# A change to a kernel

A Trainium2 kernel in raw Bass. Each change is traced through the code before it is run; then its result is given, and at the end why.

## The inputs

The reference program's inputs, by name, type and shape:

~~~text
L0_attn_x: float32 [8, 512, 128]
L0_attn_wavelengths: float32 [128]
L0_attn_phase_bias: float32 [128]
L0_attn_Wq: float32 [128, 128]
L0_attn_bq: float32 [128]
L0_attn_Wk: float32 [128, 128]
L0_attn_bk: float32 [128]
L0_attn_Wv: float32 [128, 128]
L0_attn_bv: float32 [128]
L0_attn_Wo: float32 [128, 128]
L0_attn_bo: float32 [128]
L0_ffn_gate_w: float32 [8, 128]
L0_ffn_expert_w: float32 [8, 128, 128]
L1_attn_W_in: float32 [128, 512]
L1_attn_K_conv: float32 [4, 1, 256]
L1_attn_b_conv: float32 [256]
L1_attn_W_x: float32 [128, 96]
L1_attn_W_dt: float32 [64, 256]
L1_attn_b_dt: float32 [256]
L1_attn_A_log: float32 [256, 16]
L1_attn_D: float32 [256]
L1_attn_W_out: float32 [256, 128]
L1_attn_b_out: float32 [128]
L1_ffn_sim_matrix: float32 [128, 16]
L1_ffn_gates: float32 [16]
L1_ffn_q_proj: float32 [16, 128, 64]
L1_ffn_k_proj: float32 [16, 128, 64]
L1_ffn_v_proj: float32 [16, 128, 64]
L1_ffn_o_proj: float32 [16, 64, 128]
~~~

## The kernel

This version passes the check below. Parts that the changes do not touch are left out, as marked.

~~~python
from contextlib import ExitStack
import math
import numpy as np
import concourse.bass as bass
from concourse import mybir
F32 = mybir.dt.float32
BF16 = mybir.dt.bfloat16
ALU = mybir.AluOpType
ACT = mybir.ActivationFunctionType
AX = mybir.AxisListType.X
P = 128
NB = 8
L = 512
NT = L // P
E1 = 8
E2 = 16
HD = 64
NS = 16
DI = 256
NH = DI // P
DR = 64
W3 = 96
# ... lines 23 to 29 left out
RING = 4
def seen(count):
    return count + HEAD
PAIRS = E2 // 2
UNIT = E2 + PAIRS
AHEAD = 2
def experts_at(r, b):
    base = 2 * NB * E1 + r * NB * UNIT
    return base + (b * UNIT - PAIRS if b else 0)
def pairs_at(r, b):
    return experts_at(r, b + 1) + (E2 if b < NB - 1 else 0)
def clock_of(i):
    return i if i < E2 else i + PAIRS if i < UNIT * NB - PAIRS else i + UNIT
def unit_at(u):
    b, e = divmod(u, UNIT)
    if e < E2:
# ... lines 46 to 51 stand in the diff
            next(steps)
def by_clock(front, front_at, back, back_at):
    return [(back(b), UNIT * b, back_at) for b in range(NB)] + [(front(b), UNIT * (b - 1), front_at) for b in range(NB)]
GROUP = 4
GT = GROUP * NT
FFN = NB * E1
HALF = GROUP * E1
FFN_CLOCK = range(-HALF, FFN + 4)
def ffn_clock(front, front_at, *more):
    return [(front(G), HALF * (G - 1), front_at) for G in range(NB // GROUP)] + list(more)
def ln_at(g):
    return g - NB * (1 if g < 2 * NB else 2)
UNITS = NH * NS
ALL = NB * UNITS
ON_POOL = ()
HRING = 8
DRING = 6
FRONT7 = {"xT": -8, "rows": -6, "conv0": -4, "dlt": 0, "bcT": 2, "conv1": 8, "z0": 12, "z1": 16, "res0": 20, "res1": 22}
# ... lines 70 to 73 left out
def products(k, pool):
    return sum(on_pool(i) == pool for i in range(k))
def copies_C(s):
    return sum(i % NS in ON_POOL for i in range(s))
# ... lines 78 to 87 left out
def on_clock(front, front_at, back=None, back_at=()):
    return ([(back(b), UNITS * (b + 1), back_at) for b in range(NB)] if back else []) + [(front(b), UNITS * (b - 1), front_at) for b in range(NB)]
def step(steps, slot, at):
    if slot in at:
        next(steps, None)
def finish(steps):
    for _ in steps:
        pass
def overlapped(front, main):
    finish(front(0, 0))
    for b in range(NB):
        main(b, b % 2, front(b + 1, 1 - b % 2) if b + 1 < NB else iter(()))
class Chain:
    def __init__(self, eng, sem):
        self.eng, self.sem, self.done = eng, sem, 0
    def link(self, instruction):
        instruction.then_inc(self.sem, 1)
        self.done += 1
        self.eng.wait_ge(self.sem, self.done)
def macaron(nc, x, wl, phase, WqT, bq, WkT, bk, Wv, bv, WoT, bo, gateT, expT, W_in, K_conv, b_conv, W_x,
            W_dt, b_dt, A_log, D, W_out, b_out, sim, gates, wqkv, wo2, out):
    with ExitStack() as ctx:
# ... lines 110 to 116 left out
        def plain(name):
            return ctx.enter_context(nc.semaphore(name))
        xs = sb("xs", [P, NB * L])
        ident = sb("ident", [P, P])
        identb = sb("identb", [P, P], BF16)
# ... lines 122 to 124 left out
        pick32 = sb("pick32", [W3, 32])
        pick = sb("pick", [W3, 32, P], BF16)
        pick2 = sb("pick2", [W3, E2 // 2, 2, HD], BF16)
# ... lines 128 to 141 left out
        wqkv_sb = sb("wqkv_sb", [P, E2, 3 * HD])
# ... lines 143 to 163 left out
        xnT = [sb(f"xnT{i}", [P, L]) for i in range(2)]
        lg, eq, pos, oh1, oh2, wts, rem = (sb(n, [P, NT, E2]) for n in ("lg", "eq", "pos", "oh1", "oh2", "wts", "rem"))
        m1, m2, p1, den, anyon = (sb(n, [P, NT]) for n in ("m1", "m2", "p1", "den", "anyon"))
        ex = sb("ex", [P, NT, E2])
        w3 = sb("w3", [P, NT, W3], BF16)
        wT3 = [sb(f"wT3{i}", [W3, L], BF16) for i in range(3)]
# ... lines 170 to 174 left out
        gw3 = sb("gw3", [P, GT, W3], BF16)
        xe = [sb(f"xe{i}", [P, L]) for i in range(RING)]
# ... lines 177 to 186 left out
        v2 = sb("v2", [P, NT, 2, HD])
        qT = sb("qT", [HD, L])
        kT = sb("kT", [HD, L])
# ... lines 190 to 194 left out
        at2 = sb("at2", [P, L])
        xpad = sb("xpad", [P, L + 4])
        nmr = sb("nmr", [P, NT])
        th = sb("th", [P, L])
        thr = sb("thr", [P, L])
        u2 = [sb(f"u2{i}", [P, NH, L]) for i in range(2)]
        g2 = [sb(f"g2{i}", [P, NH, L]) for i in range(2)]
        dlt = sb("dlt", [DR + 1, L])
        az = sb("az", [P, L])
        ez = sb("ez", [P, L])
        lz = sb("lz", [P, L])
        dt_ = [sb(f"dt{i}", [P, NH, L]) for i in range(2)]
        du = [sb(f"du{i}", [P, NH, L]) for i in range(2)]
        bc_f = sb("bc_f", [P, NT, 32])
        bc_r = sb("bc_r", [P, NT, 32])
        bc3 = sb("bc3", [P, NT, W3], BF16)
        bcT3 = [sb(f"bcT3{i}", [W3, L], BF16) for i in range(2)]
        Bs = prob + prT
# ... lines 213 to 218 stand in the diff
        bias_rest, bias_part, bias_own = (t[0:3, 0:P + DI] for t in (az, ez, lz))
        gwT = wT3 + [t[0:W3, h, :].bitcast(BF16)[:, 0:L] for t in g2 for h in range(NH)] + [dt_[0][0:W3, 0, :].bitcast(BF16)[:, 0:L]]
        taps = both[:, 8:10, :]
        tap_rows = [hs[0], hs[1]]
        bank = [ctx.enter_context(nc.psum_tensor(f"bank{i}", [P, L], F32)) for i in range(8)]
        decay = [bank[0], bank[6]]
        C_bank = [bank[3], bank[1]]
        x_in = [plain(f"x_in{i}") for i in range(2)]
        w_ffn = plain("w_ffn")
        w_in = plain("w_in")
        set_pool, set_dve, set_pe, set_act = (plain(n) for n in ("set_pool", "set_dve", "set_pe", "set_act"))
        chain_dve = plain("chain_dve")
# ... lines 231 to 236 stand in the diff
        ln_rstd = sem("ln_rstd")
        xn_made = sem("xn_made")
        xT_ps = sem("xT_ps")
        xT_sb = sem("xT_sb")
        nsq_made = sem("nsq_made")
        invn_made = sem("invn_made")
        lg_ps = sem("lg_ps")
        w3_made = sem("w3_made")
        wT_ps = sem("wT_ps")
        wT_sb = sem("wT_sb")
        bc_ps = sem("bc_ps")
        xe_made = sem("xe_made")
        xe_used = sem("xe_used")
        acc_ps = sem("acc_ps")
        acc_used = sem("acc_used")
# ... lines 252 to 262 left out
        loads = [
# ... lines 264 to 266 left out
            (bo_row[:], bo.unsqueeze(0).to_broadcast([P, P])),
            (bias_rows[:, 0:P], b_out.unsqueeze(0).to_broadcast([3, P])),
            (bias_rows[:, P:P + DI], b_conv.unsqueeze(0).to_broadcast([3, DI])),
            (sig[:], gates.unsqueeze(0).to_broadcast([P, E2])),
# ... lines 271 to 284 left out
        def layer_end(eng, layer):
            eng.drain().then_inc(layer_done, 1)
            eng.wait_ge(layer_done, 4 * (layer + 1))
        block = ctx.enter_context(nc.Block())
        @block.sync
        def _(sp):
            def load_x(b):
                sp.dma_start(xs[:, b * L:(b + 1) * L].rearrange("p (j c) -> p j c", j=NT), xr[b]).then_inc(x_in[b // GROUP], 16)
            for b in range(GROUP):
                load_x(b)
            for dst, src in ffn_loads:
                sp.dma_start(dst, src).then_inc(w_ffn, 16)
            for s in progress:
                sp.sem_inc(s, HEAD)
            for b in range(GROUP, NB):
                load_x(b)
# ... lines 301 to 309 stand in the diff
            chain = Chain(pool, chain_pool)
            chain.link(pool.memset(ident[:], 0.0))
            pool.affine_select(out=ident[:], in_=ident[:], compare_op=ALU.not_equal, fill=1.0, base=0,
                               pattern=[[-1, P]], channel_multiplier=1).then_inc(set_pool, 1)
            chain.link(pool.memset(half_neg[:], -0.5))
            chain.link(pool.memset(pick32[:], 0.0))
            for part in range(3):
                chain.link(pool.affine_select(out=pick32[:], in_=pick32[:], compare_op=ALU.not_equal, fill=1.0,
                                              base=-32 * part, pattern=[[-1, 32]], channel_multiplier=1))
            chain.link(pool.iota(rev8[:], pattern=[[0, GT], [-1, E1]], base=E2, channel_multiplier=0,
                                 allow_small_or_imprecise_dtypes=True))
            pool.memset(gw3[:], 0.0).then_inc(set_pool, 1)
            def rest_of_constants():
                chain.link(pool.memset(ones[:], 1.0))
                chain.link(pool.memset(causal[:], 0.0))
                chain.link(pool.affine_select(out=causal[:], in_=causal[:], compare_op=ALU.is_ge, fill=LOW, base=0,
                                              pattern=[[-1, P]], channel_multiplier=1))
                chain.link(pool.iota(rev[:], pattern=[[0, NT], [-1, E2]], base=E2, channel_multiplier=0,
                                     allow_small_or_imprecise_dtypes=True))
                for m in (xpad[:, 0:1], xpad[:, L + 1:L + 4], w3[:], bc3[:]):
# ... lines 330 to 334 left out
                pool.tensor_copy(taps.rearrange("p a c -> p (a c)").rearrange("p (k c) -> p k c", c=P),
                                 kc[:].rearrange("p h k -> p (h k)").unsqueeze(2).to_broadcast([P, NH * 4, P])).then_inc(set_pool, 1)
# ... lines 337 to 354 left out
            def scan(layer):
                def front(b):
# ... lines 357 to 359 left out
                    for h in range(NH):
                        pool.wait_ge(dt_made, seen(NH * b + h + 1))
                        pool.wait_ge(u_made, seen(NH * b + h + 1))
                        pool.tensor_tensor(du[b % 2][:, h, :], dt_[b % 2][:, h, :], u2[b % 2][:, h, :], ALU.mult).then_inc(gates_made, 1)
                        yield
                def dB_of(k):
# ... lines 366 to 371 left out
                    pool.tensor_tensor(dB[k % DRING], du[b % 2][:, h, :], Bs[s % RING][:], ALU.mult).then_inc(dB_made, 1)
# ... lines 373 to 378 left out
                steps = on_clock(front, (-12, 17, 21))
                for U in SCAN_CLOCK:
# ... lines 381 to 385 left out
                    due(steps, U)
            def scan_weights():
                for k in range(4):
                    pool.tensor_tensor(wcv[:, k, :], win_sb[:, 0:DI], tap_rows[k // 2][:, (k % 2) * DI:(k % 2 + 1) * DI], ALU.mult)
                pool.tensor_tensor(Dmat[:], ident[:].unsqueeze(1).to_broadcast([P, NH, P]), D_sb[:].unsqueeze(2).to_broadcast([P, NH, P]), ALU.mult)
# ... lines 391 to 393 left out
                link(pool.tensor_tensor(bias_own, bias3[:], ident[0:3, 0:1].to_broadcast([3, P + DI]), ALU.mult))
                for part in (1, 2):
                    link(pool.tensor_copy(bias3[:], bias_rest))
                    link(pool.tensor_tensor(bias_rest, bias_rest, bias3[:], ALU.subtract))
                    link(pool.tensor_tensor(bias_part, bias3[:], ident[0:3, part:part + 1].to_broadcast([3, P + DI]), ALU.mult))
                    link(pool.tensor_tensor(bias_own, bias_own, bias_part, ALU.add))
                link(pool.tensor_copy(bias3[:], bias_own))
                link(pool.tensor_copy(bout3[:].rearrange("p (j c) -> p j c", j=NT), bias3[:, 0:P].unsqueeze(1).to_broadcast([3, NT, P])))
            for layer in range(6):
                if layer in (0, 2):
                    for G in range(NB // GROUP):
                        group_rstd(layer // 2, G)
                    if layer == 0:
                        rest_of_constants()
                elif layer == 4:
                    scan(layer)
                else:
                    norms(layer)
                layer_end(pool, layer)
        @block.scalar
        def _(act):
            act.preload_act_table_set("exp_and_others")
            def xT_copy(g, par, reader=None, count=None, ps=0):
                act.wait_ge(xT_ps, seen(g + 1))
# ... lines 418 to 427 stand in the diff
                        g = layer * NB + GROUP * G + s
                        act.wait_ge(gnmr_made, seen(2 * r + G + 1))
                        act.wait_ge(xT_ps, seen(g - 1))
                        for j in range(NT):
                            k = NT * s + j
                            act.activation((xn_odd if s % 2 else xn)[:, j, :], tile(GROUP * G + s, j), ACT.Identity,
                                           bias=gnmr[:, k:k + 1], scale=grstd[:, k:k + 1]).then_inc(xn_made, 1)
                    def turned(s):
                        b = GROUP * G + s
                        act.wait_ge(xT_ps, seen(layer * NB + b + 1))
                        act.activation(gxT[b], bank[0][:], ACT.Copy).then_inc(xT_sb, 1)
                    normed(0)
                    yield
                    normed(1)
                    yield
                    turned(0)
# ... lines 444 to 455 left out
                    for s in range(GROUP):
                        b = GROUP * G + s
                        act.wait_ge(wT_ps, seen(r * NB + b + 1))
                        act.activation(gwT[b][:], bank[1][0:W3, 0:L // 2].bitcast(BF16), ACT.Copy).then_inc(wT_sb, 1)
                        yield
                def prep():
# ... lines 462 to 465 left out
                    act.activation(wvo[:], bank[0][:, 0:P], ACT.Copy).then_inc(set_act, 1)
                    yield
                    act.wait_ge(set_pe, 4)
                    for k in range(2):
                        act.activation(tap_rows[k][:], bank[4 + k][:], ACT.Copy).then_inc(set_act, 1)
                    yield
                steps = ffn_clock(front, (6, 7, 8, 9, 10, 11, 17, 23, 24, 25, 26), *([(prep(), HALF, (4, 10))] if layer == 0 else []))
                for u in FFN_CLOCK:
                    due(steps, u)
            def attention(layer):
                def front(b, par):
# ... lines 477 to 482 left out
                    yield
                def main(b, par, ahead):
                    act.wait_ge(acc_ps, seen(b))
                    for k in range(NT):
                        act.wait_ge(s_ps, seen(NT * b + k + 1))
                        act.activation(PT[:, k, :], bank[2 + k % 2][:], ACT.Exp, scale=1.0 / math.sqrt(P)).then_inc(p_made, 1)
                        step(ahead, k, (0,))
                    finish(ahead)
                overlapped(front, main)
            def routed(layer, r):
                def front(b):
                    n = r * NB + b
                    act.wait_ge(xe_made, seen(experts_at(r, b - 2) + E2 if b > 1 else 0))
                    xT_copy(layer * NB + b, b % 2, ps=1)
                    yield
# ... lines 498 to 504 stand in the diff
                    act.wait_ge(qkT_ps, seen(n + 1))
                    act.activation(qT[:], bank[0][0:HD, :], ACT.Copy).then_inc(qkT_sb, 1)
                    act.activation(kT[:], bank[0][HD:P, :], ACT.Copy).then_inc(qkT_sb, 1)
                    yield
                    for t in range(NT):
                        w = (t + 1) * P
                        act.wait_ge(nmax_made, seen(NT * n + t + 1))
                        act.wait_ge(pT_ps, seen(NT * n + t - 1))
                        act.activation(prob[t % 2][:, 0:w], bank[6][:, 0:w], ACT.Exp, bias=nmax[:, t:t + 1],
                                       scale=HD ** -0.5, accum_out=dens[:, t:t + 1]).then_inc(prob_made, 1)
                        yield
                        act.wait_ge(pT_ps, seen(NT * n + t + 1))
                        act.wait_ge(at_ps, seen(NT * n + t - 1))
                        act.activation(prT[t % 2][:, 0:w], bank[0][:, 0:w], ACT.Copy).then_inc(pT_sb, 1)
                        yield
                    act.wait_ge(at_ps, seen(NT * (n + 1)))
                    act.activation(at2[:], bank[7][:], ACT.Copy).then_inc(at_sb, 1)
                    yield
                def qkv_copies(b):
                    act.wait_ge(xe_used, seen(experts_at(r, b) + E2))
                    for h in range(2):
                        qkv = bank[4 + h][:, 0:2 * 3 * HD].rearrange("p (j c) -> p j c", j=2)
                        act.activation(qk_sb[:, 2 * h:2 * h + 2, :], qkv[:, :, 0:P], ACT.Copy).then_inc(qkv_sb, 1)
                        for d in range(2):
                            act.activation(v2[:, 2 * h:2 * h + 2, d, :], qkv[:, :, P:3 * HD], ACT.Copy).then_inc(qkv_sb, 1)
                steps = by_clock(front, (6, 14, 18), back, (18, 22, 23, 25, 26, 28, 29, 31, 32, 34))
                for u in CLOCK:
                    if u % UNIT == E2 and 0 <= u < UNIT * NB:
                        qkv_copies(u // UNIT)
                    due(steps, u)
            def scan(layer):
                def front(b):
# ... lines 537 to 543 left out
                    act.activation(xpad[:, 1:L + 1], bank[7][:], ACT.Copy).then_inc(xT_sb, 1)
                    yield
                    def tanh_u(h):
                        act.wait_ge(bank7_ps, seen(IN7[f"conv{h}", b]))
                        act.activation(th[:], bank[7][:], ACT.Tanh, scale=0.5).then_inc(th_made, 1)
# ... lines 549 to 553 left out
                    act.activation(dlt[0:DR, :], bank[7][0:DR, :], ACT.Copy).then_inc(dlt_sb, 1)
                    yield
                    act.wait_ge(bank7_ps, seen(IN7["bcT", b]))
                    act.activation(bcT3[par][:], bank[7][0:W3, 0:L // 2].bitcast(BF16), ACT.Copy).then_inc(bcT_sb, 1)
# ... lines 558 to 572 left out
                    for h in range(NH):
                        act.wait_ge(bank7_ps, seen(IN7[f"res{h}", b]))
                        act.activation(thr[:], bank[7][:], ACT.Tanh, scale=0.5).then_inc(thr_made, 1)
                        yield
                def copy_B(s):
                    act.wait_ge(B_ps, seen(s + 1))
                    if s >= RING:
                        act.wait_ge(dB_made, seen(NH * (s + 1 - RING)))
                    act.activation(Bs[s % RING][:], bank[2][:], ACT.Copy).then_inc(B_sb, 1)
                def copy_C(s):
# ... lines 583 to 586 left out
                    act.activation(Cs[n % 2], C_bank[s % 2][:], ACT.Copy).then_inc(C_sb, 1)
                def decay_of(k):
# ... lines 589 to 593 left out
                    act.activation(decay[k % len(decay)][:], dt_[b % 2][:, h, :], ACT.Exp, scale=A[:, h, s:s + 1]).then_inc(dA_made, 1)
                steps = on_clock(front, (-10, -7, -1, 1, 3, 11, 13, 14, 17, 18, 21, 23))
                for U in SCAN_CLOCK:
# ... lines 597 to 600 left out
                    due(steps, U)
                    if U % 2 and 0 <= U < ALL and on_pool(U):
                        copy_C(U // 2)
            for layer, work in enumerate((lambda: ffn(0, 0), lambda: attention(1), lambda: ffn(2, 1),
                                          lambda: routed(3, 0), lambda: scan(4), lambda: routed(5, 1))):
                work()
                layer_end(act, layer)
        @block.tensor
        def _(pe):
            def xT(g, ps=0):
                pe.wait_ge(xT_sb, seen(g))
                for j in range(NT):
                    pe.wait_ge(xn_made, seen(NT * g + j + 1))
                    m = pe.transpose(bank[ps][:, j * P:(j + 1) * P], xn[:, j, :], ident[:])
                m.then_inc(xT_ps, 1)
            def logits(g, n, par, w, e):
                pe.wait_ge(xT_sb, seen(g + 1))
                pe.wait_ge(wT_sb, seen(n))
# ... lines 619 to 630 stand in the diff
                    def turned(s):
                        g = layer * NB + GROUP * G + s
                        pe.wait_ge(xT_sb, seen(g))
                        for j in range(NT):
                            pe.wait_ge(xn_made, seen(NT * g + j + 1))
                            m = pe.transpose(bank[0][:, j * P:(j + 1) * P], (xn_odd if s % 2 else xn)[:, j, :], ident[:])
                        m.then_inc(xT_ps, 1)
                    def scored(s):
                        b = GROUP * G + s
                        pe.wait_ge(xT_sb, seen(layer * NB + b + 1))
                        for j in range(NT):
                            k = NT * s + j
                            m = pe.matmul(bank[1][:, k * E1:(k + 1) * E1], gxT[b][:, j * P:(j + 1) * P], gate_sb[:], start=True, stop=True)
                        m.then_inc(lg_ps, 1)
                    if layer == 0 and G == 0:
                        pe.wait_ge(set_pool, 1)
# ... lines 647 to 652 left out
                    else:
                        pe.wait_ge(wT_sb, seen(r * NB + GROUP * G))
# ... lines 655 to 667 left out
                    for s in range(GROUP):
                        b = GROUP * G + s
                        if s:
                            pe.wait_ge(wT_sb, seen(r * NB + b))
                        rows = bank[1][0:W3, 0:L // 2].bitcast(BF16)
                        for j in range(NT):
                            m = pe.transpose(rows[:, j * P:(j + 1) * P], gw3[:, NT * s + j, :], identb[:])
                        m.then_inc(wT_ps, 1)
                        yield
                def prep():
                    pe.wait_ge(w_in, LOADED)
                    pe.matmul(bank[0][:, 0:P], wv_sb[:], wo_sb[:], start=True, stop=True).then_inc(set_pe, 1)
                    pe.wait_ge(wT_sb, seen(NB))
# ... lines 681 to 687 left out
                    for k in range(4):
                        for h in range(NH):
                            m = pe.matmul(bank[4 + k // 2][:, (k % 2) * DI + h * P:(k % 2) * DI + (h + 1) * P], tap_of[:, h, k, :], ident[:], start=True, stop=True)
                    m.then_inc(set_pe, 1)
                    yield
                def spread(u):
                    b, e = divmod(u, E1)
                    if e == 0:
                        pe.wait_ge(wT_sb, seen(r * NB + b + 1))
                    if u > 1:
                        pe.wait_ge(xe_made, seen(base + u - 1))
                    pe.matmul(bank[2 + u % 2][:], pick[:, e, :], gwT[b][:], start=True, stop=True).then_inc(bc_ps, 1)
                def unit(u):
                    b, e = divmod(u, E1)
                    pe.wait_ge(xe_made, seen(base + u + 1))
                    if e == 0 and b > 1:
                        pe.wait_ge(acc_used, seen(layer * NB + b - 1))
                    for j in range(NT):
                        m = pe.matmul(bank[7 - b % 2][:, j * P:(j + 1) * P], xe[u % RING][:, j * P:(j + 1) * P], exp_sb[:, e, :],
                                      start=(e == 0 and j == 0), stop=(e == E1 - 1 and j == NT - 1))
                    m.then_inc(xe_used, 1)
                steps = ffn_clock(front, (7, 8, 9, 10, 11, 12, 23, 24, 25, 26), *([(prep(), HALF, (5, 9))] if layer == 0 else []))
                for u in FFN_CLOCK:
                    if u == 0:
                        for k in range(AHEAD):
                            spread(k)
                    if 0 <= u < FFN:
                        if u + AHEAD < FFN:
                            spread(u + AHEAD)
                        unit(u)
                    due(steps, u)
            def attention(layer):
                def front(b, par):
# ... lines 721 to 724 left out
                    for k, w in enumerate((wq_sb, wk_sb)):
                        pe.wait_ge(turn_used, seen(2 * b - 1 + k))
                        pe.matmul(bank[4 + k][:], w[:], xnT[par][:], start=True, stop=True).then_inc(qk_ps, 1)
                    yield
                    pe.wait_ge(v_made, seen(b))
                    for j in range(NT):
                        m = pe.matmul(bank[6][:, j * P:(j + 1) * P], xnT[par][:, j * P:(j + 1) * P], wvo[:], start=True, stop=True)
# ... lines 732 to 745 left out
                        pe.wait_ge(p_made, seen(NT * b + k + 1))
                        for j in range(NT):
                            m = pe.matmul(bank[(7, 1)[j // 2]][:, (j % 2) * (P + 2):(j % 2 + 1) * (P + 2)],
                                          PT[:, k, j * P:(j + 1) * P], vext[:, k, :],
                                          start=(k == 0 and j % 2 == 0), stop=(k == NT - 1 and j % 2 == 1))
                    m.then_inc(acc_ps, 1)
                    finish(ahead)
                overlapped(front, main)
            def routed(layer, r):
                base = experts_at(r, 0)
                def front(b):
                    n = r * NB + b
                    g = layer * NB + b
                    pe.wait_ge(wT_sb, seen(2 * NB + n))
                    xT(g, ps=1)
# ... lines 761 to 767 stand in the diff
                    g = layer * NB + b
                    def scores(t):
                        pe.wait_ge(prob_made, seen(NT * n + t))
                        s = bank[6]
                        q = qT[:, t * P:(t + 1) * P]
                        pe.matmul(s[:, t * P:(t + 1) * P], q, kT[:, t * P:(t + 1) * P], start=True, stop=False)
                        m = pe.matmul(s[:, t * P:(t + 1) * P], identb[:], causal[:], start=False, stop=True)
                        if t:
                            m = pe.matmul(s[:, 0:t * P], q, kT[:, 0:t * P], start=True, stop=True)
                        m.then_inc(sc_ps, 1)
                    def turned(t):
                        pe.wait_ge(prob_made, seen(NT * n + t + 1))
                        pe.wait_ge(pT_sb, seen(NT * n + t))
                        for k in range(t + 1):
                            m = pe.transpose(bank[0][:, k * P:(k + 1) * P], prob[t % 2][:, k * P:(k + 1) * P], ident[:])
# ... lines 783 to 793 left out
                    for j in range(NT):
                        m = pe.transpose(bank[0][:, j * P:(j + 1) * P], qk_sb[:, j, :], ident[:])
# ... lines 796 to 800 left out
                    turned(0)
                    scores(1)
                    yield
                    turned(1)
                    scores(2)
                    yield
                    attended(0)
                    yield
                    turned(2)
                    scores(3)
                    yield
                    attended(1)
                    yield
                    attended(2)
                    yield
                    turned(3)
# ... lines 817 to 831 stand in the diff
                        pe.wait_ge(qkv_sb, seen(6 * (r * NB + b)))
                    for j in range(NT):
                        x_e = xe[i % RING][:, j * P:(j + 1) * P]
                        if e < E2:
                            m = pe.matmul(bank[4 + j // 2][:, (j % 2) * 3 * HD:(j % 2 + 1) * 3 * HD], x_e, wqkv_sb[:, e, :],
                                          start=(e == 0 and j % 2 == 0), stop=(e == E2 - 1 and j % 2 == 1))
                        else:
                            m = pe.matmul(bank[7][:, j * P:(j + 1) * P], x_e, wo2_sb[:, e - E2, :],
# ... lines 840 to 851 stand in the diff
            def scan(layer):
                def into_bank7(name, b):
                    if (name, b) not in BEFORE7:
                        return
                    last, c = BEFORE7[name, b]
                    h = int(last[-1]) if last[-1] in "01" else 0
                    if last == "xT":
                        pe.wait_ge(xT_sb, seen(layer * NB + c + 1))
                    elif last == "rows":
                        pe.wait_ge(rows_read, seen(c + 1))
                    elif last == "bcT":
                        pe.wait_ge(bcT_sb, seen(c + 1))
                    elif last == "dlt":
                        pe.wait_ge(dlt_sb, seen(c + 1))
                    elif last == "out":
                        pe.wait_ge(acc_used, seen(layer * NB + c + 1))
                    else:
                        pe.wait_ge({"conv": u_made, "res": g_made, "z": dt_made}[last[:-1]], seen(NH * c + h + 1))
                def front(b):
                    g, par = layer * NB + b, b % 2
                    into_bank7("xT", b)
                    for j in range(NT):
                        pe.wait_ge(xn_made, seen(NT * g + j + 1))
                        m = pe.transpose(bank[7][:, j * P:(j + 1) * P], xn[:, j, :], ident[:])
# ... lines 876 to 878 left out
                    into_bank7("rows", b)
# ... lines 880 to 898 left out
                    rows = bank[7][0:W3, 0:L // 2].bitcast(BF16)
                    for j in range(NT):
                        m = pe.transpose(rows[:, j * P:(j + 1) * P], bc3[:, j, :], identb[:])
# ... lines 902 to 912 left out
                def back(b):
# ... lines 914 to 922 left out
                def spread_B(s):
# ... lines 924 to 927 left out
                    pe.matmul(bank[2][:], pick[:, s % NS, :], bcT3[s // NS % 2][:], start=True, stop=True).then_inc(B_ps, 1)
                def spread_C(s):
# ... lines 930 to 935 left out
                    pe.matmul(C_bank[s % 2][:], pick[:, NS + s % NS, :], bcT3[s // NS % 2][:], start=True, stop=True).then_inc(C_ps, 1)
# ... lines 937 to 941 left out
                def sum_of(k):
                    pool = on_pool(k)
                    pe.wait_ge(hc_pool if pool else hc_dve, seen(products(k + 1, pool)))
                    pe.matmul(bank[4 + k % NH][:], ident[:], hc[k % HRING], start=False, stop=(SUM_RANK[k] == sums_of(k // UNITS, k % NH))).then_inc(hc_used, 1)
                steps = on_clock(front, (-8, -6, -4, -2, 0, 2, 8, 10, 12, 16, 20, 22), back, (OUT7,))
                for U in SCAN_CLOCK:
# ... lines 948 to 957 left out
                    due(steps, U)
# ... lines 959 to 963 left out
        def _(dve):
            chain = Chain(dve, chain_dve)
            link = chain.link
            def over(v, e):
                return v.unsqueeze(2).to_broadcast([P, NT, e])
            def over16(v):
                return v.unsqueeze(2).to_broadcast([P, GT, E1])
            dve.wait_ge(set_pool, 2)
            link(dve.tensor_copy(identb[:], ident[:]))
            link(dve.tensor_copy(pick[:], pick32[:].unsqueeze(2).to_broadcast([W3, 32, P])))
            dve.tensor_copy(pick2[:].rearrange("k e a c -> k (e a) c"), pick32[:, 0:E2].unsqueeze(2).to_broadcast([W3, E2, HD])).then_inc(set_dve, 1)
# ... lines 975 to 994 left out
            def argmax(v, top, onehot, e):
                link(dve.tensor_reduce(top, v, AX, ALU.max))
                link(dve.tensor_tensor(eq[:, :, 0:e], v, over(top, e), ALU.is_equal))
                link(dve.tensor_tensor(pos[:, :, 0:e], eq[:, :, 0:e], rev[:, :, 0:e], ALU.mult))
                link(dve.tensor_reduce(p1[:], pos[:, :, 0:e], AX, ALU.max))
                link(dve.tensor_tensor(onehot, rev[:, :, 0:e], over(p1[:], e), ALU.is_equal))
            def top_two(e):
                argmax(lg[:, :, 0:e], m1[:], oh1[:, :, 0:e], e)
                link(dve.scalar_tensor_tensor(rem[:, :, 0:e], oh1[:, :, 0:e], LOW, lg[:, :, 0:e], ALU.mult, ALU.add))
                yield
                argmax(rem[:, :, 0:e], m2[:], oh2[:, :, 0:e], e)
            def three_parts(v, r, parts, e, done):
                link(dve.tensor_copy(parts[:, :, 0:e], v))
                link(dve.tensor_tensor(r, v, parts[:, :, 0:e], ALU.subtract))
                link(dve.tensor_copy(parts[:, :, 32:32 + e], r))
                link(dve.tensor_tensor(r, r, parts[:, :, 32:32 + e], ALU.subtract))
                dve.tensor_copy(parts[:, :, 64:64 + e], r).then_inc(done, 1)
            def ffn(layer, r):
                base = r * FFN
                def front(G):
# ... lines 1015 to 1064 left out
                    dve.wait_ge(wT_ps, seen(r * NB + GROUP * G))
# ... lines 1066 to 1072 left out
                def prep():
                    dve.wait_ge(w_in, LOADED)
                    dve.tensor_tensor(simq[:], sim_sb[:], sim_sb[:], ALU.mult).then_inc(set_dve, 1)
                    dve.tensor_copy(bv_wide[:], cols[:, 4:5].to_broadcast([P, P])).then_inc(set_dve, 1)
# ... lines 1077 to 1096 left out
                def residual(b):
                    dve.wait_ge(xe_used, seen(base + E1 * (b + 1)))
                    dve.scalar_tensor_tensor(seq(b), bank[7 - b % 2][:], 0.5, seq(b), ALU.mult, ALU.add).then_inc(acc_used, 1)
                steps = ffn_clock(front, (0, 1, 2, 3, 4, 6, 13, 14, 15, 16, 19, 20, 21, 22), *([(prep(), HALF, (1, 2, 7, 13, 19))] if layer == 0 else []))
                for u in FFN_CLOCK:
                    if 0 <= u < FFN:
                        b, e = divmod(u, E1)
                        if e == 0:
                            dve.wait_ge(xT_sb, seen(layer * NB + b + 1))
                        dve.wait_ge(bc_ps, seen(base + u + 1))
                        dve.wait_ge(xe_used, seen(base + u + 1 - RING))
                        dve.tensor_tensor(xe[u % RING][:], gxT[b], bank[2 + u % 2][:], ALU.mult).then_inc(xe_made, 1)
                    if u >= E1 and u % E1 == 2:
                        residual(u // E1 - 1)
                    due(steps, u)
            def attention(layer):
                def front(b, par):
# ... lines 1114 to 1127 left out
                    dve.tensor_tensor(vext[:, :, 0:P], bank[6][:].rearrange("p (j c) -> p j c", j=NT),
                                      brow[:].unsqueeze(1).to_broadcast([P, NT, P]), ALU.add).then_inc(v_made, 1)
# ... lines 1130 to 1142 left out
                overlapped(front, main)
            def routed(layer, r):
                base = experts_at(r, 0)
                def front(b):
# ... lines 1147 to 1150 left out
                    dve.tensor_scalar(nsq[:], nsq[:], TINY, None, ALU.max).then_inc(nsq_made, 1)
                    yield
                    dve.wait_ge(invn_made, seen(n + 1))
                    dve.wait_ge(lg_ps, seen(2 * NB + n + 1))
                    link(dve.tensor_tensor(lg[:], bank[1][:, 0:NT * E2].rearrange("p (j e) -> p j e", e=E2), over(invn[:], E2), ALU.mult))
                    link(dve.tensor_tensor(lg[:], lg[:], sig[:].unsqueeze(1).to_broadcast([P, NT, E2]), ALU.subtract))
                    yield from top_two(E2)
                    yield
                    link(dve.tensor_tensor(oh1[:], oh1[:], oh2[:], ALU.add))
                    link(dve.tensor_scalar(eq[:], lg[:], 0.0, None, ALU.is_gt))
                    link(dve.tensor_scalar(anyon[:], m1[:], 0.0, None, ALU.is_le))
                    link(dve.tensor_tensor(oh1[:], oh1[:], over(anyon[:], E2), ALU.mult))
                    link(dve.tensor_tensor(eq[:], eq[:], oh1[:], ALU.add))
                    yield
                    link(dve.tensor_scalar(m1[:], m1[:], 0.0, None, ALU.max))
                    link(dve.tensor_scalar(lg[:], lg[:], 0.0, None, ALU.max))
# ... lines 1167 to 1179 stand in the diff
                    for t in range(NT):
                        dve.wait_ge(sc_ps, seen(NT * n + t + 1))
                        link(dve.tensor_reduce(smax[:, t:t + 1], bank[6][:, 0:(t + 1) * P], AX, ALU.max))
                        dve.tensor_scalar(nmax[:, t:t + 1], smax[:, t:t + 1], -HD ** -0.5, None, ALU.mult).then_inc(nmax_made, 1)
                        yield
                    dve.wait_ge(at_sb, seen(n + 1))
                    link(dve.tensor_scalar(rden[:], dens[:], 2.0, None, ALU.mult))
                    link(dve.reciprocal(rden[:], rden[:]))
                    yield
                    dve.wait_ge(xe_used, seen(pairs_at(r, b) + PAIRS))
                    for j in range(NT):
# ... lines 1191 to 1197 stand in the diff
                        b, e = divmod(u, UNIT)
                        if e == 0:
# ... lines 1200 to 1208 stand in the diff
                    g, par = layer * NB + b, b % 2
                    next(norm(g, b))
                    yield
                    dve.wait_ge(ln_rstd, seen(ln_at(g) + 1))
                    dve.wait_ge(xn_made, seen(NT * g))
                    dve.scalar_tensor_tensor(nmr[:], mv[:, :, 0], -1.0, rstd[:], ALU.mult, ALU.mult).then_inc(nmr_made, 1)
                    yield
                    dve.wait_ge(bank7_ps, seen(IN7["rows", b]))
                    dve.tensor_copy(bc_f[:], bank[7][:, 0:NT * 32].rearrange("p (j e) -> p j e", e=32)).then_inc(rows_read, 1)
                    dve.wait_ge(rows_read, seen(b + 1))
                    if b:
                        dve.wait_ge(bcT_sb, seen(b))
                    three_parts(bc_f[:], bc_r[:], bc3, 32, bc3_made)
                    yield
                    def u_of(h):
                        dve.wait_ge(th_made, seen(NH * b + h + 1))
                        if b >= 2:
                            dve.wait_ge(Du_done, seen(NH * (b - 2) + h + 1))
                        dve.scalar_tensor_tensor(u2[par][:, h, :], th[:], 1.0, bank[7][:], ALU.add, ALU.mult).then_inc(u_made, 1)
# ... lines 1228 to 1231 left out
                    for h in range(NH):
                        dve.wait_ge(ln_made, seen(NH * b + h + 1))
                        dve.scalar_tensor_tensor(dt_[par][:, h, :], bank[7][:], 0.0, lz[:], ALU.max, ALU.add).then_inc(dt_made, 1)
                        yield
                    for h in range(NH):
                        dve.wait_ge(thr_made, seen(NH * b + h + 1))
                        dve.scalar_tensor_tensor(g2[par][:, h, :], thr[:], 1.0, bank[7][:], ALU.add, ALU.mult).then_inc(g_made, 1)
                        yield
                def back(b):
# ... lines 1241 to 1263 left out
                steps = on_clock(front, (-13, -11, -5, 0, 12, 15, 19, 22, 24), back, (4, 5, 8))
                for U in SCAN_CLOCK:
# ... lines 1266 to 1269 left out
                    due(steps, U)
# ... lines 1271 to 1274 left out
def kernel(**inputs):
# ... lines 1276 to 1294 left out
    for name, v in laid.items():
        v = _np.ascontiguousarray(v)
        arrays[f"in_{name}_dram"] = v
        args.append(nc.dram_tensor(f"in_{name}_dram", v.shape, _mybir.dt.from_np(v.dtype), kind="ExternalInput").ap())
    args.append(nc.dram_tensor("out_0_dram", (8, 512, 128), _mybir.dt.float32, kind="ExternalOutput").ap())
# ... lines 1300 to 1302 left out
~~~

## The check

Each version is built for the chip and then run in the instruction-level simulator with its race detector on. The run must end, and the outputs must be finite and agree with the reference within bounds. A version can fail by a data race, a semaphore race, a deadlock, NaN or inf, wrong values, a read of memory that it has not written, or a refusal by the build. The simulator fills memory that was never written with NaN and refuses most reads of bytes that still belong to an earlier tile.

## Change 1, to the kernel above

~~~diff
--- before.py
+++ after.py
@@ -46,6 +46,11 @@
         return u - (PAIRS if b else 0) if 0 <= b < NB else None
     return (u - PAIRS if b < NB else u - UNIT) if 1 <= b <= NB else None
 CLOCK = range(-UNIT, UNIT * (NB + 1) + 8)
+SLOTS = 8
+LOOK = 6
+def wide_count(r, i):
+    n = r * NB * UNIT + i
+    return sum(1 if clock_of(m % (NB * UNIT)) % UNIT < E2 else 2 for m in range(n % SLOTS, n + 1, SLOTS))
 def due(gens, u):
     for steps, start, at in gens:
         if u - start in at:
@@ -213,6 +218,9 @@
         dB = [both[:, i, :] for i in range(DRING)]
         hc = [both[:, DRING + i, :] for i in range(HRING)]
         yg = both[:, DRING + HRING:16, :]
+        wide = [t[:, h, :] for t in dt_ + du for h in range(NH)]
+        w_rows = nc.dram_tensor("w_rows", [2 * NB, E2, L], F32).ap()
+        rows_sb = [t[0:E2, :] for t in (th, thr)]
         hs = [sb(f"hs{i}", [P, L]) for i in range(HRING - RING)] + xe
         Cs = [at2[:], qk_sb[:].rearrange("p j c -> p (j c)")]
         xn_odd = prob[0][:].rearrange("p (j c) -> p j c", j=NT)
@@ -231,6 +239,8 @@
         chain_pool = plain("chain_pool")
         layer_done = plain("layer_done")
         stored = plain("stored")
+        rows_out = plain("rows_out")
+        wide_in = [plain(f"wide_in{i}") for i in range(SLOTS)]
         gvar_made, grstd_made, gnmr_made, gex_in, gex_out, gw3_made = (
             sem(n) for n in ("gvar_made", "grstd_made", "gnmr_made", "gex_in", "gex_out", "gw3_made"))
         ln_var = sem("ln_var")
@@ -301,9 +311,37 @@
             with nc.allow_non_contiguous_dma(reason="small vectors, one element to a partition"):
                 for dst, src in loads:
                     sp.dma_start(dst, src).then_inc(w_in, 16)
-            for b in range(NB):
+            def store(b):
                 sp.wait_ge(acc_used, seen(5 * NB + b + 1))
                 sp.dma_start(outr[b], xs[:, b * L:(b + 1) * L].rearrange("p (j c) -> p j c", j=NT)).then_inc(stored, 16)
+            def rows_to_dram(r, b):
+                sp.wait_ge(wT_sb, seen(2 * NB + r * NB + b + 1))
+                sp.dma_start(w_rows[r * NB + b], rows_sb[b % 2]).then_inc(rows_out, 16)
+            def widen(r, i):
+                n = r * NB * UNIT + i
+                b, e = divmod(clock_of(i), UNIT)
+                c = b if e < E2 else b - 1
+                if e == 0:
+                    sp.wait_ge(rows_out, 16 * (r * NB + c + 1))
+                if n >= SLOTS:
+                    sp.wait_ge(xe_made, seen(2 * FFN + n + 1 - SLOTS))
+                if e < E2:
+                    sp.dma_start(wide[n % SLOTS], w_rows[r * NB + c, e:e + 1, :].to_broadcast([P, L])).then_inc(wide_in[n % SLOTS], 16)
+                else:
+                    for k in range(2):
+                        row = NH * (e - E2) + k
+                        sp.dma_start(wide[n % SLOTS][k * HD:(k + 1) * HD, :], w_rows[r * NB + c, row:row + 1, :].to_broadcast([HD, L])).then_inc(wide_in[n % SLOTS], 16)
+            for r in range(2):
+                sent = 0
+                for u in CLOCK:
+                    if (u - 20) % UNIT == 0 and 0 <= (u - 20) // UNIT + 1 < NB:
+                        rows_to_dram(r, (u - 20) // UNIT + 1)
+                    while sent < NB * UNIT and clock_of(sent) <= u + LOOK:
+                        widen(r, sent)
+                        sent += 1
+                    if r and (u - 4) % UNIT == 0 and 0 <= (u - 4) // UNIT - 2 < NB - 1:
+                        store((u - 4) // UNIT - 2)
+            store(NB - 1)
             sp.wait_ge(stored, 16 * NB)
         @block.gpsimd
         def _(pool):
@@ -418,10 +456,6 @@
                 if reader is not None:
                     act.wait_ge(reader, seen(count))
                 act.activation(xnT[par][:], bank[ps][:], ACT.Copy).then_inc(xT_sb, 1)
-            def wT_copy(n, slot, spreads):
-                act.wait_ge(wT_ps, seen(n + 1))
-                act.wait_ge(bc_ps, seen(spreads))
-                act.activation(wT3[slot][:], bank[1][0:W3, 0:L // 2].bitcast(BF16), ACT.Copy).then_inc(wT_sb, 1)
             def ffn(layer, r):
                 def front(G):
                     def normed(s):
@@ -498,7 +532,10 @@
                     act.wait_ge(ex_in, seen(n + 1))
                     act.activation(ex[:], lg[:], ACT.Exp).then_inc(ex_out, 1)
                     yield
-                    wT_copy(2 * NB + n, b % 3, pairs_at(r, b - 3) + PAIRS if b > 2 else experts_at(r, 0))
+                    act.wait_ge(wT_ps, seen(2 * NB + n + 1))
+                    if n > 1:
+                        act.wait_ge(rows_out, 16 * (n - 1))
+                    act.activation(rows_sb[b % 2], bank[1][0:E2, :], ACT.Copy).then_inc(wT_sb, 1)
                     yield
                 def back(b):
                     n = r * NB + b
@@ -619,12 +656,6 @@
                 for j in range(NT):
                     m = pe.matmul(bank[1][:, j * e:(j + 1) * e], xnT[par][:, j * P:(j + 1) * P], w[:, 0:e], start=True, stop=True)
                 m.then_inc(lg_ps, 1)
-            def transpose3(parts, ready, count, done):
-                pe.wait_ge(ready, count)
-                rows = bank[1][0:W3, 0:L // 2].bitcast(BF16)
-                for j in range(NT):
-                    m = pe.transpose(rows[:, j * P:(j + 1) * P], parts[:, j, :], identb[:])
-                m.then_inc(done, 1)
             def ffn(layer, r):
                 base = r * FFN
                 def front(G):
@@ -761,7 +792,10 @@
                     yield
                     logits(g, 2 * NB + n, b % 2, simn, E2)
                     yield
-                    transpose3(w3, w3_made, seen(n + 1), wT_ps)
+                    pe.wait_ge(w3_made, seen(n + 1))
+                    for j in range(NT):
+                        m = pe.transpose(bank[1][0:E2, j * P:(j + 1) * P], wts[:, j, :], ident[:])
+                    m.then_inc(wT_ps, 1)
                     yield
                 def back(b):
                     n = r * NB + b
@@ -817,15 +851,6 @@
                     yield
                     attended(3)
                     yield
-                def spread(i):
-                    b, e = divmod(clock_of(i), UNIT)
-                    pe.wait_ge(xe_made, seen(base + i - 1))
-                    if e < E2:
-                        pe.wait_ge(wT_sb, seen(2 * NB + r * NB + b + 1))
-                        pe.matmul(bank[2 + i % 2][:], pick[:, e, :], wT3[b % 3][:], start=True, stop=True).then_inc(bc_ps, 1)
-                    else:
-                        pe.matmul(bank[2 + i % 2][:], pick2[:, e - E2, :, :].rearrange("p a c -> p (a c)"), wT3[(b - 1) % 3][:],
-                                  start=True, stop=True).then_inc(bc_ps, 1)
                 def unit(i, b, e):
                     pe.wait_ge(xe_made, seen(base + i + 1))
                     if e == 0:
@@ -840,12 +865,8 @@
                                           start=(e == E2 and j == 0), stop=(e == UNIT - 1 and j == NT - 1))
                     m.then_inc(xe_used, 1)
                 steps = by_clock(front, (5, 7, 17), back, (18, 20, 23, 26, 28, 29, 30, 31, 32, 33))
-                spreads = 0
                 for u in CLOCK:
                     i = unit_at(u)
-                    while spreads < NB * UNIT and clock_of(spreads) <= u + AHEAD:
-                        spread(spreads)
-                        spreads += 1
                     if i is not None:
                         unit(i, *divmod(u, UNIT))
                     due(steps, u)
@@ -1167,13 +1188,11 @@
                     dve.tensor_tensor(lg[:], lg[:], over(m1[:], E2), ALU.subtract).then_inc(ex_in, 1)
                     yield
                     dve.wait_ge(ex_out, seen(n + 1))
+                    dve.wait_ge(wT_ps, seen(2 * NB + n))
                     link(dve.tensor_tensor(wts[:], ex[:], eq[:], ALU.mult))
                     link(dve.tensor_reduce(den[:], wts[:], AX, ALU.add))
                     link(dve.reciprocal(den[:], den[:]))
-                    link(dve.tensor_tensor(wts[:], wts[:], over(den[:], E2), ALU.mult))
-                    yield
-                    dve.wait_ge(wT_ps, seen(2 * NB + n))
-                    three_parts(wts[:], rem[:], w3, E2, w3_made)
+                    dve.tensor_tensor(wts[:], wts[:], over(den[:], E2), ALU.mult).then_inc(w3_made, 1)
                     yield
                 def back(b):
                     n = r * NB + b
@@ -1191,7 +1210,7 @@
                         m = dve.scalar_tensor_tensor(tile(b, j), bank[7][:, j * P:(j + 1) * P], rden[:, j:j + 1], tile(b, j), ALU.mult, ALU.add)
                     m.then_inc(acc_used, 1)
                     yield
-                steps = by_clock(front, (0, 1, 3, 4, 10, 11, 12, 13, 15, 16), back, (22, 25, 28, 31, 37, 50))
+                steps = by_clock(front, (0, 1, 3, 4, 10, 11, 12, 13, 15), back, (22, 25, 28, 31, 37, 50))
                 for u in CLOCK:
                     i = unit_at(u)
                     if i is not None:
@@ -1200,9 +1219,10 @@
                             dve.wait_ge(xT_sb, seen(layer * NB + b + 1))
                         if e == E2:
                             dve.wait_ge(at_sb, seen(r * NB + b))
-                        dve.wait_ge(bc_ps, seen(base + i + 1))
+                        slot = (r * NB * UNIT + i) % SLOTS
+                        dve.wait_ge(wide_in[slot], 16 * wide_count(r, i))
                         dve.wait_ge(xe_used, seen(base + i + 1 - RING))
-                        dve.tensor_tensor(xe[i % RING][:], xnT[b % 2][:] if e < E2 else at2[:], bank[2 + i % 2][:], ALU.mult).then_inc(xe_made, 1)
+                        dve.tensor_tensor(xe[i % RING][:], xnT[b % 2][:] if e < E2 else at2[:], wide[slot], ALU.mult).then_inc(xe_made, 1)
                     due(steps, u)
             def scan(layer):
                 def front(b):
~~~

### Trace

1. The diff, in order.
- Constants: adds `SLOTS = 8`, `LOOK = 6` and `wide_count`, which counts DMA completions per slot.
- Buffers: adds `wide` (eight [128,512] views of `dt_` and `du`), the DRAM tensor `w_rows` [16,16,512], and `rows_sb` (16 partitions of `th` and `thr`).
- Semaphores: adds `rows_out` and `wide_in[0..7]`, all made with `plain`.
- SP: the final store loop becomes `store`, `rows_to_dram`, `widen` and a clocked loop for r = 0, 1.
- ScalarE: `wT_copy` goes. The copy now takes `bank[1][0:E2, :]` to `rows_sb`, after a `rows_out` wait.
- TensorE: `transpose3` goes, replaced by fp32 transposes of `wts` into bank 1. `spread` and its use of banks 2 and 3 in `routed` go too.
- VectorE: the `wts` chain now ends in `w3_made`, the three-part split is gone, and the front clock has nine entries. The product reads `wide[slot]` after `wide_in[slot]`.

2. Slots and wide counts. `dt_ + du` gives 4 tensors × NH = 2, so 8 views, matching SLOTS. `PAIRS = 8` and `UNIT = 24`, so one round has `NB * UNIT = 192` units.
- r = 1 starts at n = 192, and 192 % 8 = 0.
- n = 0: slot 0, `wide_count` 1, so the VectorE wait is 16 and one DMA adds 16.
- i = 32 has clock 32 + 8 = 40, and 40 % 24 = 16, so it is a pair unit with two DMAs. m = 0, 8, 16, 24, 32 in slot 0 have clocks 0, 8, 24, 32, 40, so the count is 1+1+1+1+2 = 6 and the wait is 96. SP issues four singles and one double before that, also 96.
- The last, n = 383, sums its slot's history in the same way.

The wait equals everything issued up to that use. The next DMA on the slot waits for `xe_made`, so later completions cannot fill the count. The Trainium skill warns about DMAs sharing a semaphore; here both halves of a pair must land in full to reach the target. The counts agree.

3. Slot reuse. `sp.wait_ge(xe_made, seen(2 * FFN + n + 1 - SLOTS))`: 2·64 = 128 equals `experts_at(0, 0)`. At n = 8 the target is seen(129), reached when VectorE has finished unit 0, the reader of slot 0. This closes write-after-read within the round.

4. Do the borrowed buffers collide with other layers? SP does not take part in `layer_end` (four engines add to 4 per layer).
- `gwT` uses part of `dt_[0]` in layer 2. The first `widen` waits on `rows_out`, whose DMA waits for `wT_sb` seen(17), produced in layer 3 behind the barrier.
- The same gate for r = 1 needs `wT_sb` seen(25), which belongs to layer 5, so scan layer 4 is over.
- At the end of round 0 all `xe_made` products are done before VectorE leaves layer 3, so scan cannot overwrite a live wide row.
- `th` and `thr` are read by row DMAs that precede the widen DMAs consumed in the same layer.

No collision appears here.

5. The row path on the compute engines. `w3_made` is incremented by the last `wts` instruction. TensorE waits seen(n+1) and transposes four [128,16] blocks to `bank[1][0:16, ...]`: fp32 in, fp32 PSUM out, 2 KiB, one bank.
- ScalarE waits `wT_ps` and copies 16 partitions to SBUF, legal for that engine.
- `rows_sb[b % 2]` is reused at n = 2 after `rows_out` ≥ 16, the DMA of row 0; at n = 15 after 224, that is 14 row DMAs. Each reuse of a half waits for the DMA two earlier. A shared `rows_out` with two row DMAs in flight would be a question under the partial-increment rule.
- `wts` rewriting is held by `dve.wait_ge(wT_ps, seen(2 * NB + n))`, placed before the first `wts` write. Logits into bank 1 are held by `wT_sb` seen(n) in `logits`.

These hold.

6. SP's own order. Question: is each row DMA issued before the `widen` that waits for it? The queue is one instruction stream, and a wait on the issuing sequencer holds everything behind it; the Trainium skill says the wait happens on the issuing sequencer before dispatch.
- `for u in CLOCK` starts at u = -24.
- Row issue: `(u - 20) % UNIT == 0 and 0 <= (u - 20) // UNIT + 1 < NB`. b = 0 needs (u - 20) // 24 = -1 with remainder 0, so u = -4. At u = -24, -44 % 24 = 4, so nothing. u = -28 would give b = -1 and lies outside the range.
- Widen: `clock_of(sent) <= u + LOOK`. `clock_of(0)` is 0, so it is first true at u = -6, where (-26) % 24 = 22 and no row DMA is issued.

So at u = -6 `widen(0, 0)` runs: n = 0, b = 0, e = 0, c = 0, and it emits `sp.wait_ge(rows_out, 16 * (0 + 0 + 1))`, a wait for 16. The first `rows_to_dram(0, 0)` is emitted at u = -4, after that wait on the same engine.

7. Could anything else raise `rows_out`? It is made by `plain`, and the only `.then_inc(rows_out, 16)` is in `rows_to_dram`, which SP alone calls. HEAD increments go to `progress`; the wait here is written without `seen`, and the name is new and made by `plain`, not by the `sem(...)` calls whose waits use `seen`. ScalarE only waits on it. It stays at zero, so SP stops for good.

8. Does the pattern recur? `clock_of(16) = 24`, reached at u = 18, wants `rows_out` 32, while `rows_to_dram(0, 1)` comes at u = 20. Every batch has the same two-tick inversion, so it is systematic.

9. What hangs behind it. No `wide_in[0]` increment is issued. VectorE at unit 0 of layer 3 stands on `dve.wait_ge(wide_in[slot], 16)`, so `xe_made` stops, TensorE's `unit(0)` waits for `xe_made`, and layer 3 never ends. No store is issued either.

10. Other build-time refusals. `transpose3` and `wT_copy` have no remaining caller in the printed lines, and `spread` in `ffn` is a separate function. The DRAM broadcast repeats a source, which the Trainium skill permits. No SBUF is added, since all new tiles are views. No refusal shows.

11. Weighing. The slot counts, buffer borrowing and row path hold. The certain fault is the SP queue waiting for a row DMA that stands later in its own program, on every schedule and at the first widened unit, before any later hazard can matter. The forecast is a deadlock in layer 3.

Verdict before the run: it deadlocks (chance of passing: 3 in 100).

### Result

The version deadlocked.

~~~text
DeadlockException: Deadlock detected!
simulate(): machine quiescent with 28 timeline(s) still parked — deadlock:
  core 0 I-12121: parked on SemWait { wait: SyncWait { sync_type: semaphore, id: 113, ant_name: Some("wide_in0"), wait_mode: sem_ge_imm, wait_value: Some(16), wait_reg: None }, receive_overhead_ns: 11 }
  core 0 I-1227: parked on SemWait { wait: SyncWait { sync_type: semaphore, id: 127, ant_name: Some("ln_var"), wait_mode: sem_ge_imm, wait_value: Some(74), wait_reg: None }, receive_overhead_ns: 35 }
  core 0 I-155: parked on SemWait { wait: SyncWait { sync_type: semaphore, id: 112, ant_name: Some("rows_out"), wait_mode: sem_ge_imm, wait_value: Some(16), wait_reg: None }, receive_overhead_ns: 0 }
[cut]
~~~

## Trying a fix

Steps 6 to 9 found it: I-155, parked on `rows_out` for 16, is the first `widen`'s wait, and `wide_in0` at 16 is its VectorE victim; the list is cut. Each row DMA must precede its `widen`; moving it to tick 18 serves every batch and keeps `LOOK`.

~~~diff
--- before.py
+++ after.py
@@ -335,6 +335,6 @@
                 sent = 0
                 for u in CLOCK:
-                    if (u - 20) % UNIT == 0 and 0 <= (u - 20) // UNIT + 1 < NB:
-                        rows_to_dram(r, (u - 20) // UNIT + 1)
+                    if (u - 18) % UNIT == 0 and 0 <= (u - 18) // UNIT + 1 < NB:
+                        rows_to_dram(r, (u - 18) // UNIT + 1)
                     while sent < NB * UNIT and clock_of(sent) <= u + LOOK:
                         widen(r, sent)
~~~

At u = 24b - 6 the row DMA now stands before the `while` that reaches clock 24b. Units through clock 24b - 1 are issued earlier, so the products before the ScalarE copy at 24b - 6 do not need anything behind SP's `wT_sb` wait. The stores keep their place after the widens that they need. The remaining risk is a race over the borrowed `dt_`, `du`, `th` or `thr` in left-out lines, which the deadlock hid. A pass is likely. Chance of passing: 83 in 100.

The patched version passed the check.

The run confirms that row DMAs at tick 18 end the deadlock, and no race shows over the borrowed `dt_`, `du`, `th` and `thr` in the simulator; the patched version was not run on a chip. The patch cures the fault: each row DMA now precedes its wait, which stays. It adds no wait and gives up no part of the change; `LOOK = 6` stands. No other printed place shows the same slip.

## Why change 1 failed

The deciding rule comes from the code's order, with the Trainium skill's page "DMA: Bandwidth & Descriptors": a semaphore wait is made on the issuing sequencer before dispatch, so it also holds a DMA that stands behind it. Before the change the weight spread ran on TensorE after a `wT_sb` wait that ScalarE answered. The TensorE transpose that ScalarE needed for it stood earlier on the same queue, at u = 24b - 7 against u = 24b - 2 for the first spread of batch b, so the wait could end. A chip would be harmed too: SP would hang (not run).

The trace in hindsight. Step 6 decided it by comparing two ticks on one queue, and step 7 closed the escape by finding no other incrementer.

Step 5 left a question about two row DMAs sharing `rows_out`. The code answers it: in the patched version SP's wait for row b at u = 24b - 6 precedes row b + 1 at u = 24b + 18, so only one is in flight. The pass of the patched version agrees with the slot counts of steps 2 and 3 but settles nothing about a chip. Step 10 on callers rested on the printed lines only.

To carry over. When one engine's program both issues a DMA and waits for its completion, check for every batch that the DMA is emitted before the wait that counts it. In a clocked loop, compare the tick of each with any look-ahead counted on the waiting side; at equal ticks the order in the loop body decides.
